# A change to a kernel

A Trainium2 kernel in raw Bass. Each change is traced through the code before it is run; then its result is given, and at the end why.

## The inputs

The reference program's inputs, by name, type and shape:

~~~text
x: float32 [16, 128, 256]
cond_2048: float32 [16, 256]
L0_cond_Wq: float32 [128, 128]
L0_cond_Wo: float32 [128, 128]
L1_cond_ada_w: float32 [256, 1536]
L1_cond_ada_b: float32 [1536]
L1_cond_qkv_w: float32 [256, 6144]
L1_cond_qkv_b: float32 [6144]
L1_cond_out_w: float32 [2048, 256]
L1_cond_out_b: float32 [256]
L1_cond_ffn_w1: float32 [256, 1024]
L1_cond_ffn_b1: float32 [1024]
L1_cond_ffn_w2: float32 [1024, 256]
L1_cond_ffn_b2: float32 [256]
~~~

## The kernel

This version passes the check below. Parts that the changes do not touch are left out, as marked.

~~~python
from contextlib import ExitStack
import concourse.bass as bass
from concourse import mybir
ALU = mybir.AluOpType
ACT = mybir.ActivationFunctionType
F32 = mybir.dt.float32
F32R = mybir.dt.float32r
I32 = mybir.dt.int32
AX_X = mybir.AxisListType.X
P = 128
B, T, DIM = 16, 128, 256
NH, DK = 8, 16
UNITS = B // 2 * 4
NEG = -1e30
H, DH = 16, 128
KT = DIM // P
INNER = H * DH
MLP = 4 * DIM
MC = MLP // P
GB = 4
NG = B // GB
GT = GB * T
ROWS_ONE = 48
EPS = 1e-6
QKV_COLS = KT * 3 * INNER
W_COLS = QKV_COLS + H * DIM
CHUNK = 1024
SC = DH ** -0.5
FFN_COLS = KT * MLP + MC * DIM
X2_COL = FFN_COLS
HID_COL = X2_COL + KT * B * T
C_AQ, C_AK, C_BH, C_RA, C_CA, C_CB, C_ID = 0, 1, 2, 3, 4, 5, 8
def wait(eng, sem, value):
    if not isinstance(value, int) or value > 0:
        eng.wait_ge(sem, value)
def build(nc, x, cond, Wq, Wo, ada_w, ada_b, qkv_w, qkv_b, out_w, out_b, ffn_w1, ffn_b1, ffn_w2, ffn_b2, consts, out):
    top = ExitStack()
    def sem(name):
        return top.enter_context(nc.semaphore(name))
    def sb(ctx, name, shape, dt=F32):
        return ctx.enter_context(nc.sbuf_tensor(name, shape, dt))
    with top:
        X = sb(top, "X", [P, B, DIM])
        w_hi = sb(top, "w_hi", [P, W_COLS], F32R)
        w_lo = sb(top, "w_lo", [P, W_COLS], F32R)
        cst = sb(top, "cst", [P, C_ID + P])
# ... lines 47 to 55 left out
        ident = cst[:, C_ID:C_ID + P]
        psum = [top.enter_context(nc.psum_tensor(f"bank{i}", [P, 512], F32)) for i in range(4)]
        ring = top.enter_context(nc.psum_tensor("ring", [P, 4, 512], F32))
# ... lines 59 to 61 left out
        kept = nc.dram_tensor("kept", (B, T, DIM), F32).ap()
# ... lines 63 to 73 left out
def first_block(nc, sem, sb, x, cond, Wq, Wo, ada_w, ada_b, qkv_w, qkv_b, out_w, out_b, ffn_b1, ffn_b2,
                consts, X, w_hi, w_lo, cst, ada, gb1, gb2, qkvb, qb_s, adab, ob, b1, b2, ident, psum, ring):
    vbank, tbank, O = psum[0], psum[1], [psum[2], psum[3]]
    with ExitStack() as ctx:
        wqo = sb(ctx, "wqo", [P, 2, P])
        wqoT = sb(ctx, "wqoT", [P, 2, P])
        wst = sb(ctx, "wst", [P, 4, P])
        cnd = sb(ctx, "cnd", [B, DIM])
        cndT = sb(ctx, "cndT", [P, KT, B])
        mb = sb(ctx, "mb", [P, 512])
        R = sb(ctx, "R", [P, 512])
        C = sb(ctx, "C", [P, 512])
        xs = sb(ctx, "xs", [P, 512])
        hs = sb(ctx, "hs", [P, 512], F32R)
        qst = sb(ctx, "qst", [P, 4, 512], F32R)
        kst = sb(ctx, "kst", [P, 4, 512], F32R)
        qst2 = sb(ctx, "qst2", [P, 512], F32R)
        mcol = sb(ctx, "mcol", [P, 4, P])
        pt = sb(ctx, "pt", [P, 2, 1024])
        V = sb(ctx, "V", [P, 4, NH, DK + 1])
        rin = sb(ctx, "rin", [P, 2, 2 * NH])
        ctxs = sb(ctx, "ctxs", [P, 4, P])
        ctxT = sb(ctx, "ctxT", [P, 512])
        stage = sb(ctx, "stage", [P, 2, CHUNK])
        l_small, l_w, l_x0, l_x, l_ada, l_mb, l_xs = (sem(n) for n in (
            "l_small", "l_w", "l_x0", "l_x", "l_ada", "l_mb", "l_xs"))
        l_st = [sem("l_st0"), sem("l_st1")]
        pe_wT, wT_done, pe_ada, ada_done, set_done, wst_done, pool_set = (sem(n) for n in (
            "pe_wT", "wT_done", "pe_ada", "ada_done", "set_done", "wst_done", "pool_set"))
        pe_proj, act_h, dve_st, pool_st, pe_s, dve_max, pe_t, dve_q2, pe_st, act_exp, pe_pv = (sem(n) for n in (
            "pe_proj", "act_h", "dve_st", "pool_st", "pe_s", "dve_max", "pe_t", "dve_q2", "pe_st", "act_exp", "pe_pv"))
        pe_v, act_v, dve_rin, dve_ctx, pe_ctxT, act_ctxT, pe_out, dve_x, dve_rc, act_hi, pool_lo = (sem(n) for n in (
            "pe_v", "act_v", "dve_rin", "dve_ctx", "pe_ctxT", "act_ctxT", "pe_out", "dve_x", "dve_rc", "act_hi",
            "pool_lo"))
        qkv_v = qkv_w.rearrange("(k p) n -> p k n", p=P)
        outw_v = out_w.rearrange("(h p) n -> p h n", p=P)
        NGR = UNITS // 4
        def run(eng, step):
            for n in range(-4, 4):
                step(n // 4, n % 4)
            with eng.Fori(1, NGR - 1) as g:
                for t in range(4):
                    step(g, t)
            for n in range(UNITS - 4, UNITS + 2):
                step(n // 4, n % 4)
        def unit(g, t, ahead):
            u = g * 4 + t + ahead
            if isinstance(u, int) and not 0 <= u < UNITS:
                return None, None
            return u, (t + ahead) % 4
        def pair(g):
            return not isinstance(g, int) or 0 <= g < NGR
        with nc.Block() as block:
            @block.sync
            def _(sp):
                sp.dma_start(cst[:, :], consts).then_inc(l_small, 16)
                sp.dma_start(wqo[:, 0, :], Wq).then_inc(l_w, 16)
                sp.dma_start(wqo[:, 1, :], Wo).then_inc(l_w, 16)
                sp.dma_start(cnd[:, :], cond).then_inc(l_w, 16)
                sp.dma_start(X[:, 0:2, :], x[0:2].rearrange("b p d -> p b d")).then_inc(l_x0, 16)
                def mask(g):
                    wait(sp, dve_rc, g)
                    src = cond[2 * g:2 * g + 2, :].rearrange("b d -> (b d)").partition_broadcast(P)
                    sp.dma_start(mb[:, :], src).then_inc(l_mb, 16)
                def statics(g):
                    wait(sp, pe_v, g)
                    sp.dma_start(xs[:, :].rearrange("p (b d) -> p b d", b=2),
                                 x[2 * g:2 * g + 2].rearrange("b p d -> p b d")).then_inc(l_xs, 16)
                mask(0)
                statics(0)
                sp.dma_start(pt[:, :, :].rearrange("p a n -> p (a n)")[:, 0:6 * DIM], ada_w[0:P, :]).then_inc(l_ada, 16)
                sp.dma_start(stage[:, :, :].rearrange("p a n -> p (a n)")[:, 0:6 * DIM],
                             ada_w[P:2 * P, :]).then_inc(l_ada, 16)
                sp.dma_start(X[:, 2:B, :], x[2:B].rearrange("b p d -> p b d")).then_inc(l_x, 16)
                for dst, src, n in ((adab, ada_b, 12), (ob, out_b, KT), (b1, ffn_b1, MC), (b2, ffn_b2, KT)):
                    sp.dma_start(dst[:, :], src.rearrange("(n p) -> p n", p=P),
                                 allow_slow_non_contiguous=True).then_inc(l_small, 16)
                sp.dma_start(qkvb[:, :, :], qkv_b.rearrange("(s h p) -> p s h", s=3, p=P),
                             allow_slow_non_contiguous=True).then_inc(l_small, 16)
                for c in range(W_COLS // CHUNK):
                    if c < 2:
                        sp.wait_ge(ada_done, 1)
                    else:
                        sp.wait_ge(pool_lo, 2 * (c - 1))
                    if c < QKV_COLS // CHUNK:
                        k, n = divmod(c, 3 * INNER // CHUNK)
                        src = qkv_v[:, k, n * CHUNK:(n + 1) * CHUNK]
                        dst = stage[:, c % 2, :]
                    else:
                        n = c - QKV_COLS // CHUNK
                        src = outw_v[:, n * 4:n * 4 + 4, :]
                        dst = stage[:, c % 2, :].rearrange("p (h n) -> p h n", h=4)
                    sp.dma_start(dst, src).then_inc(l_st[c % 2], 16)
                    if c % 2 == 1 and c // 2 + 1 < NGR:
                        mask(c // 2 + 1)
                        statics(c // 2 + 1)
            @block.gpsimd
            def _(pool):
                pool.memset(mcol[:, :, :], 0.0)
                pool.memset(wst[:, :, :], 0.0)
                pool.memset(V[:, :, :, :], 1.0).then_inc(pool_set, 1)
                def step(g, t):
                    u, j = unit(g, t, 3)
                    if u is not None:
                        if t == 1:
                            wait(pool, dve_rc, g + 2)
                        wait(pool, dve_st, u + 1)
                        pool.tensor_tensor(qst[:, j, :], qst[:, j, :].bitcast(F32), R[:, :], ALU.mult)
                        pool.tensor_tensor(kst[:, j, :], kst[:, j, :].bitcast(F32), C[:, :],
                                           ALU.mult).then_inc(pool_st, 1)
                    n, _ = unit(g, t, 0)
                    if n is not None:
                        wait(pool, act_hi, n + 1)
                        cols = bass.ds(n * 512, 512)
                        pool.tensor_tensor(w_lo[:, cols], stage[:, t // 2, t % 2 * 512:t % 2 * 512 + 512],
                                           w_hi[:, cols].bitcast(F32), ALU.subtract).then_inc(pool_lo, 1)
                run(pool, step)
            @block.tensor
            def _(pe):
                pe.wait_ge(l_small, 96)
                pe.wait_ge(l_w, 48)
                for i in range(2):
                    nc.tensor.transpose(tbank[:, i * P:(i + 1) * P], wqo[:, i, :], ident)
# ... lines 197 to 208 left out
                pe.wait_ge(ada_done, 1)
                pe.wait_ge(wst_done, 1)
                pe.wait_ge(pool_set, 1)
                pe.wait_ge(l_x0, 16)
                def values(g):
                    wait(pe, l_xs, 16 * (g + 1))
                    for bk in range(4):
                        last = nc.tensor.matmul(tbank[:, bk * P:(bk + 1) * P], xs[:, bk * P:(bk + 1) * P],
                                                wqoT[:, 0, :], start=True, stop=True)
                    last.then_inc(pe_v, 1)
                def pv(n, j, b):
                    for s in range(2):
                        for qt in range(2):
                            col = qt * 8 * (DK + 1) + (2 * j + s) * (DK + 1)
                            for kt in range(2):
                                p0 = (s * 2 + kt) * 256 + qt * P
                                last = nc.tensor.matmul(O[b][:, col:col + DK + 1], pt[:, b, p0:p0 + P],
                                                        V[:, b * 2 + kt, 2 * j + s, :], start=(kt == 0),
                                                        stop=(kt == 1))
                    last.then_inc(pe_pv, 1)
                def scores(u, ju, b):
                    wait(pe, dve_max, 2 * u + b)
                    for qt in range(2):
                        for s in range(2):
                            r = slice(64 * s, 64 * s + 64)
                            q0 = b * 256 + qt * P
                            last = nc.tensor.matmul(ring[:, s, qt * 256:qt * 256 + 256], qst[r, ju, q0:q0 + P],
                                                    kst[r, ju, b * 256:b * 256 + 256], start=True, stop=True)
                    last.then_inc(pe_s, 1)
                def shifted(u, ju, b):
                    wait(pe, act_exp, 2 * u + b)
                    for kt in range(2):
                        for s in range(2):
                            r = slice(64 * s, 64 * s + 64)
                            k0 = b * 256 + kt * P
                            last = nc.tensor.matmul(ring[:, 2 + s, kt * 256:kt * 256 + 256], kst[r, ju, k0:k0 + P],
                                                    qst2[r, b * 256:b * 256 + 256], start=True, stop=True)
                    last.then_inc(pe_st, 1)
                def step(g, t):
                    n, j = unit(g, t, 0)
                    u1, j1 = unit(g, t, 1)
                    u2, j2 = unit(g, t, 2)
                    u4, j4 = unit(g, t, 4)
                    if u1 is not None:
                        wait(pe, dve_max, 2 * u1 + 2)
                        if t == 0:
                            wait(pe, act_v, g + 1)
                        elif t == 1 and pair(g - 1):
                            wait(pe, act_ctxT, g)
                        elif t == 2 and pair(g - 1):
                            wait(pe, dve_x, g)
                        for i in range(4):
                            last = nc.tensor.transpose(tbank[:, i * P:(i + 1) * P], mcol[:, i, :], ident)
                        last.then_inc(pe_t, 1)
                    if u2 is not None:
                        wait(pe, pool_st, u2 + 1)
                        scores(u2, j2, 0)
                    if n is not None:
                        if t == 0:
                            wait(pe, act_v, g + 1)
                            wait(pe, dve_ctx, g)
                        wait(pe, act_exp, 2 * n + 1)
                        pv(n, j, 0)
                    if u1 is not None:
                        wait(pe, dve_q2, u1 + 1)
                        shifted(u1, j1, 0)
                    if t == 0 and pair(g - 1):
                        wait(pe, dve_ctx, g)
                        for i in range(4):
                            last = nc.tensor.transpose(tbank[:, i * P:(i + 1) * P], ctxs[:, i, :], ident)
                        last.then_inc(pe_ctxT, 1)
                    if t == 1 and pair(g - 1):
                        wait(pe, act_ctxT, g)
                        nc.tensor.matmul(tbank[:, :], wqoT[:, 1, :], ctxT[:, :], start=True,
                                         stop=True).then_inc(pe_out, 1)
                    if n is not None:
                        wait(pe, act_exp, 2 * n + 2)
                        pv(n, j, 1)
                    if t == 3 and pair(g + 1):
                        values(g + 1)
                    if u2 is not None:
                        scores(u2, j2, 1)
                    if u1 is not None:
                        shifted(u1, j1, 1)
                    if u4 is not None:
                        wait(pe, dve_st, u4)
                        if t == 0 and isinstance(g, int) and g == 0:
                            pe.wait_ge(l_x, 16)
                        nc.tensor.matmul(vbank[:, :].rearrange("p (b d) -> p b d", b=2), wst[:, j4, :],
                                         X[:, bass.ds(g * 2 + 2, 2), :], start=True, stop=True).then_inc(pe_proj, 1)
                run(pe, step)
            @block.scalar
            def _(act):
                def step(g, t):
                    if t == 0 and pair(g - 1):
                        wait(act, pe_ctxT, g)
                        nc.scalar.copy(ctxT[:, :], tbank[:, :]).then_inc(act_ctxT, 1)
                    u, _ = unit(g, t, 1)
                    def exponentials(b):
                        wait(act, pe_st, 2 * u + b + 1)
                        wait(act, pe_pv, 2 * (u - 1) + b + 1)
                        nc.scalar.activation(pt[:, b, :], ring[:, 2:4, :], ACT.Exp,
                                             scale=DK ** -0.5).then_inc(act_exp, 1)
                    if u is not None:
                        exponentials(0)
                    if t == 3 and pair(g + 1):
                        wait(act, pe_v, g + 2)
                        if isinstance(g, int) and g == -1:
                            act.wait_ge(pool_set, 1)
                        nc.scalar.copy(V[:, :, :, 0:DK],
                                       tbank[:, :].rearrange("p (k h d) -> p k h d", k=4, h=NH)).then_inc(act_v, 1)
                    if u is not None:
                        exponentials(1)
                    u4, _ = unit(g, t, 4)
                    if u4 is not None:
                        wait(act, pe_proj, u4 + 1)
                        nc.scalar.activation(hs[:, :], vbank[:, :], ACT.Identity,
                                             bias=cst[:, C_BH:C_BH + 1]).then_inc(act_h, 1)
                    n, _ = unit(g, t, 0)
                    if n is not None:
                        wait(act, l_st[t // 2], 16 * (g + 1))
                        nc.scalar.copy(w_hi[:, bass.ds(n * 512, 512)],
                                       stage[:, t // 2, t % 2 * 512:t % 2 * 512 + 512]).then_inc(act_hi, 1)
                run(act, step)
            @block.vector
            def _(dve):
                count = [0]
                def chain(ins):
                    count[0] += 1
                    ins.then_inc(set_done, 1)
                    dve.wait_ge(set_done, count[0])
                dve.wait_ge(pe_wT, 1)
                chain(dve.tensor_copy(wqoT[:, :, :], tbank[:, 0:256].rearrange("p (i n) -> p i n", i=2)))
                dve.tensor_copy(cndT[:, :, :], tbank[:, 256:256 + KT * B].rearrange("p (k n) -> p k n", k=KT)
                                ).then_inc(wT_done, 1)
                dve.wait_ge(pool_set, 1)
                wv = wst[:, :, :].rearrange("p j (s e d) -> p (j s) e d", s=2, d=DK)
                for slot in range(3):
                    last = dve.tensor_copy(wv[:, :, slot, :], wqoT[:, 0, :].rearrange("p (h d) -> p h d", h=NH))
                last.then_inc(wst_done, 1)
                dve.wait_ge(pe_ada, 1)
                chain(dve.tensor_tensor(ada[:, :, :], vbank[:, 0:12 * B].rearrange("p (m b) -> p m b", m=12),
                                        adab[:, :, None].to_broadcast([P, 12, B]), ALU.add))
                chain(dve.tensor_scalar(ada[:, 2:4, :], ada[:, 2:4, :], 1.0, None, ALU.add))
                chain(dve.tensor_scalar(ada[:, 8:10, :], ada[:, 8:10, :], 1.0, None, ALU.add))
                chain(dve.tensor_tensor(gb1[:, :, :], ada[:, 4:6, :], ob[:, :, None].to_broadcast([P, KT, B]), ALU.mult))
                chain(dve.tensor_tensor(gb2[:, :, :], ada[:, 10:12, :], b2[:, :, None].to_broadcast([P, KT, B]),
                                        ALU.mult))
                dve.tensor_scalar(qb_s[:, :], qkvb[:, 0, :], SC, None, ALU.mult).then_inc(ada_done, 1)
                def step(g, t):
                    if t == 0 and pair(g - 1):
                        wait(dve, pe_pv, 8 * g)
                        ov = [o[:, 0:16 * (DK + 1)].rearrange("p (h d) -> p h d", d=DK + 1) for o in O]
                        for b in range(2):
                            last = dve.reciprocal(rin[:, b, :], ov[b][:, :, DK])
                        last.then_inc(dve_rin, 1)
                        wait(dve, dve_rin, g)
                        for b in range(2):
                            last = dve.tensor_tensor(
                                ctxs[:, 2 * b:2 * b + 2, :].rearrange("p q (h d) -> p (q h) d", d=DK),
                                ov[b][:, :, 0:DK], rin[:, b, :, None].to_broadcast([P, 2 * NH, DK]), ALU.mult)
                        last.then_inc(dve_ctx, 1)
                    u, ju = unit(g, t, 1)
                    if u is not None:
                        wait(dve, pe_t, u + 1)
                        dve.tensor_tensor(qst2[:, :], tbank[:, :], qst[:, ju, :].bitcast(F32),
                                          ALU.add).then_inc(dve_q2, 1)
                    u2, _ = unit(g, t, 2)
                    def maxima(b):
                        wait(dve, pe_s, 2 * u2 + b + 1)
                        dst = mcol[:, 2 * b:2 * b + 2, :].rearrange("p q (s r) -> p s q r", s=2)[
                            :, :, :, ROWS_ONE + 1]
                        src = ring[:, 0:2, :].rearrange("p s (q k) -> p s q k", q=2)
                        dve.tensor_reduce(dst, src, AX_X, ALU.max, negate=True).then_inc(dve_max, 1)
                    if u2 is not None:
                        maxima(0)
                    if t == 1 and pair(g - 1):
                        wait(dve, pe_out, g)
                        xg = X[:, bass.ds(g * 2 - 2, 2), :]
                        dve.tensor_tensor(xg, tbank[:, :].rearrange("p (b d) -> p b d", b=2), xg,
                                          ALU.add).then_inc(dve_x, 1)
                    if t == 1 and pair(g + 1):
                        wait(dve, pool_st, 4 * g + 4)
                        wait(dve, l_mb, 16 * (g + 2))
                        dve.tensor_scalar(R[:, :], mb[:, :], cst[:, C_RA:C_RA + 1], None, ALU.mult)
                        dve.tensor_scalar(C[:, :], mb[:, :], cst[:, C_CA:C_CA + 1], cst[:, C_CB:C_CB + 1],
                                          ALU.mult, ALU.add).then_inc(dve_rc, 1)
                    u, ju = unit(g, t, 3)
                    if u is not None:
                        wait(dve, act_h, u + 1)
                        h = hs[:, :].bitcast(F32)
                        dve.scalar_tensor_tensor(qst[:, ju, :], h, cst[:, C_AQ:C_AQ + 1], vbank[:, :],
                                                 ALU.mult, ALU.add)
                        dve.scalar_tensor_tensor(kst[:, ju, :], h, cst[:, C_AK:C_AK + 1], vbank[:, :],
                                                 ALU.mult, ALU.add).then_inc(dve_st, 1)
                    if u2 is not None:
                        maxima(1)
                run(dve, step)
def layernorm(nc, sem, sb, tag, X, ada, scale0, shift0, ident, banks, xf, ffn_weights=None, save=None):
    with ExitStack() as ctx:
        xn = sb(ctx, f"xn_{tag}", [P, B, DIM])
# ... lines 410 to 416 left out
        with nc.Block() as block:
            if save:
                @block.sync
                def _(sp):
                    sp.dma_start(save[0].rearrange("b p d -> p b d"), X[:, :, :]).then_inc(save[1], 16)
            if ffn_weights:
                w1, w2, raw, w_hi, w_lo = ffn_weights
                @block.sync
                def _(sp):
                    sp.dma_start(raw[:, 0:KT * MLP].rearrange("p (k n) -> p k n", k=KT),
                                 w1.rearrange("(k p) n -> p k n", p=P)).then_inc(l_raw, 16)
                    sp.dma_start(raw[:, KT * MLP:FFN_COLS].rearrange("p (c n) -> p c n", c=MC),
                                 w2.rearrange("(c p) n -> p c n", p=P)).then_inc(l_raw, 16)
                @block.gpsimd
                def _(pool):
                    for i in range(2):
                        cols = slice(i * KT * MLP, (i + 1) * KT * MLP)
                        pool.wait_ge(act_whi, i + 1)
                        pool.tensor_tensor(w_lo[:, cols], raw[:, cols], w_hi[:, cols].bitcast(F32),
                                           ALU.subtract).then_inc(pool_wlo, 1)
            @block.tensor
            def _(pe):
                for g in range(NG):
                    for b in range(GB):
                        pe.wait_ge(dve_xn, g * GB + b + 1)
                        for k in range(KT):
                            last = nc.tensor.transpose(banks[2 * g + k][:, b * T:(b + 1) * T],
                                                       xn[:, g * GB + b, k * P:(k + 1) * P], ident)
                    last.then_inc(pe_xt, 1)
            @block.scalar
            def _(act):
                if ffn_weights:
                    act.wait_ge(l_raw, 32)
                    for i in range(2):
                        cols = slice(i * KT * MLP, (i + 1) * KT * MLP)
                        nc.scalar.copy(w_hi[:, cols], raw[:, cols]).then_inc(act_whi, 1)
                for g in range(NG):
                    act.wait_ge(pe_xt, g + 1)
                    for b in range(GB * g, GB * g + GB):
                        last = nc.scalar.activation(xf[:, 0, b * T:(b + 1) * T],
                                                    banks[2 * g][:, (b - GB * g) * T:(b - GB * g + 1) * T],
                                                    ACT.Identity, bias=ada[:, shift0, b:b + 1],
                                                    scale=ada[:, scale0, b:b + 1])
                    last.then_inc(act_m, 1)
# ... lines 461 to 463 left out
                def chain(ins):
                    count[0] += 1
                    ins.then_inc(chained, 1)
                    dve.wait_ge(chained, count[0])
# ... lines 468 to 499 left out
        last = nc.tensor.matmul(bank, w(k), x(k), start=(start and i == 0), stop=(stop and i == len(terms) - 1))
    return last
def attention(nc, sem, sb, saved, x1f, X, w_hi, w_lo, ada, gb1, qkvb, qb_s, ident, banks):
    UN = NG * H
    Qb, Kb, Vb, Sb, Tb, Ob = banks[0:6]
    Yb = banks[6:8]
    with ExitStack() as ctx:
        x1h = sb(ctx, "x1h", [P, KT, GT], F32R)
        x1l = sb(ctx, "x1l", [P, KT, GT], F32R)
        Q = sb(ctx, "Q", [P, 2, GT])
        K = sb(ctx, "K", [P, 2, GT])
        V = sb(ctx, "Vv", [P, 2, GB, 2 * DH])
# ... lines 512 to 517 left out
        sums = sb(ctx, "sums", [P, 2, GB])
# ... lines 519 to 524 left out
        def run(eng, step):
            step(-1, H - 1)
            for h in range(H):
                step(0, h)
            with eng.Fori(1, NG - 1) as g:
                for h in range(H):
                    step(g, h)
            for h in range(H):
                step(NG - 1, h)
            for h in range(4):
                step(NG, h)
        def unit(g, h, ahead):
            u = g * H + h + ahead
            if isinstance(u, int) and not 0 <= u < UN:
                return None
            return u
# ... lines 541 to 621 left out
            def _(act):
                def step(g, h):
                    n, prev, nxt = unit(g, h, 0), unit(g, h, -1), unit(g, h, 1)
                    hn = (h + 1) % H
                    if h == H - 1 and group(g + 1):
                        wait(act, pe_vv, H * (g + 1))
                        nc.scalar.copy(x1h[:, :, :], x1f[:, :, bass.ds((g + 1) * GT, GT)]).then_inc(act_x1, 1)
                    if h == 1 and group(g - 1):
                        wait(act, pe_y, H * g)
                        for b in range(GB):
                            last = nc.scalar.activation(yg[:, 0, b * T:(b + 1) * T], Yb[0][:, b * T:(b + 1) * T],
                                                        ACT.Identity, bias=gb1[:, 0, bass.ds((g - 1) * GB + b, 1)],
                                                        scale=ada[:, 4, bass.ds((g - 1) * GB + b, 1)])
                        last.then_inc(act_y, 1)
                    if n is not None:
                        wait(act, dve_mx, n + 1)
                        wait(act, pe_pt, n - 1)
                        for b in range(GB):
                            last = nc.scalar.activation(probs[:, h % 2, b, :], Sb[:, b * T:(b + 1) * T], ACT.Exp,
                                                        bias=nm[:, h % 2, b:b + 1],
                                                        accum_out=sums[:, h % 2, b:b + 1])
                        last.then_inc(act_ex, 1)
                    if prev is not None:
                        wait(act, pe_o, prev + 1)
                        nc.scalar.activation(oh[:, :], Ob[:, :], ACT.Identity,
                                             bias=qkvb[:, 2, (h - 1) % H:(h - 1) % H + 1]).then_inc(act_oh, 1)
                    if nxt is not None:
                        wait(act, pe_q, nxt + 1)
                        nc.scalar.activation(Q[:, hn % 2, :], Qb[:, :], ACT.Identity, bias=qb_s[:, hn:hn + 1],
                                             scale=SC).then_inc(act_q, 1)
                        wait(act, pe_k, nxt + 1)
                        nc.scalar.activation(K[:, hn % 2, :], Kb[:, :], ACT.Identity,
                                             bias=qkvb[:, 1, hn:hn + 1]).then_inc(act_k, 1)
                run(act, step)
# ... lines 656 to 697 left out
            def _(pool):
                def step(g, h):
                    n = unit(g, h, 0)
                    if n is not None:
                        wait(pool, dve_ri, n + 1)
                        pool.tensor_tensor(probs[:, h % 2, :, :], probs[:, h % 2, :, :],
                                           rinv[:, h % 2, :, None].to_broadcast([P, GB, T]),
                                           ALU.mult).then_inc(pool_p, 1)
                run(pool, step)
def ffn(nc, sem, sb, kept, x2f, X, w_hi, w_lo, ada, gb2, b1, ident, banks, out):
    UN = NG * MC
# ... lines 709 to 719 left out
        def run(eng, step):
            for c in range(MC - 2, MC):
                step(-1, c)
            for c in range(MC):
                step(0, c)
            with eng.Fori(1, NG - 1) as g:
                for c in range(MC):
                    step(g, c)
            for c in range(MC):
                step(NG - 1, c)
            for c in range(2):
                step(NG, c)
        def unit(g, c, ahead):
            u = g * MC + c + ahead
            if isinstance(u, int) and not 0 <= u < UN:
                return None
            return u
# ... lines 737 to 740 left out
            def _(pe):
                def step(g, c):
                    m, nxt = unit(g, c, 0), unit(g, c, 2)
                    cn = (c + 2) % MC
                    gn = g + (c + 2) // MC
                    if nxt is not None:
                        if cn == 0:
                            wait(pe, dve_x2, gn + 1)
                        wait(pe, act_g, nxt - 1)
                        products(nc, Hb[c % 2][:, :],
                                 lambda k: w_hi[:, k * MLP + cn * P:k * MLP + (cn + 1) * P],
                                 lambda k: w_lo[:, k * MLP + cn * P:k * MLP + (cn + 1) * P],
                                 lambda k: x2[0][:, k, bass.ds(gn * GT, GT)],
                                 lambda k: x2[1][:, k, bass.ds(gn * GT, GT)],
                                 True, True, range(KT)).then_inc(pe_f1, 1)
                    if m is not None:
                        wait(pe, dve_hl, m + 1)
                        if c == 0:
                            wait(pe, act_y2, g)
                            wait(pe, dve_y2, g)
                        for d in range(KT):
                            c0 = KT * MLP + c * DIM + d * P
                            last = products(nc, Yb[d][:, :], lambda k: w_hi[:, c0:c0 + P],
                                            lambda k: w_lo[:, c0:c0 + P], lambda k: hid[0][:, c % 4, :],
                                            lambda k: hid[1][:, c % 4, :], c == 0, c == MC - 1, range(1))
                        last.then_inc(pe_f2, 1)
                    if c == 1 and group(g - 1):
                        wait(pe, act_y2, g)
                        wait(pe, dve_y2, g)
                        for b in range(GB):
                            for d in range(KT):
                                last = nc.tensor.transpose(
                                    Tb[b // 2][:, b % 2 * DIM + d * P:b % 2 * DIM + (d + 1) * P],
                                    yg[:, d, b * T:(b + 1) * T], ident)
                        last.then_inc(pe_y2t, 1)
                run(pe, step)
            @block.scalar
            def _(act):
                def split(g):
                    nc.scalar.copy(x2[0][:, :, bass.ds(g * GT, GT)], x2f[:, :, bass.ds(g * GT, GT)]
                                   ).then_inc(act_x2, 1)
                def step(g, c):
                    if c == 0 and group(g - 1):
                        wait(act, pe_f2, MC * g)
                        for b in range(GB):
                            last = nc.scalar.activation(yg[:, 0, b * T:(b + 1) * T], Yb[0][:, b * T:(b + 1) * T],
                                                        ACT.Identity, bias=gb2[:, 0, bass.ds((g - 1) * GB + b, 1)],
                                                        scale=ada[:, 10, bass.ds((g - 1) * GB + b, 1)])
                        last.then_inc(act_y2, 1)
                    nxt = unit(g, c, 2)
                    if nxt is not None:
                        cn = (c + 2) % MC
                        wait(act, pe_f1, nxt + 1)
                        wait(act, dve_hl, nxt - 1)
                        nc.scalar.activation(hf[:, c % 2, :], Hb[c % 2][:, :], ACT.Gelu,
                                             bias=b1[:, cn:cn + 1]).then_inc(act_g, 1)
                        wait(act, act_g, nxt + 1)
                        nc.scalar.copy(hid[0][:, cn % 4, :], hf[:, c % 2, :]).then_inc(act_hh, 1)
                    if c == 3 and group(g + 1):
                        split(g + 1)
                split(0)
                run(act, step)
            @block.vector
            def _(dve):
                def split(g):
                    wait(dve, act_x2, g + 1)
                    dve.tensor_tensor(x2[1][:, :, bass.ds(g * GT, GT)], x2f[:, :, bass.ds(g * GT, GT)],
                                      x2[0][:, :, bass.ds(g * GT, GT)].bitcast(F32),
                                      ALU.subtract).then_inc(dve_x2, 1)
                def step(g, c):
                    if c == 0 and group(g - 1):
                        wait(dve, pe_f2, MC * g)
                        for b in range(GB):
                            last = dve.tensor_scalar(yg[:, 1, b * T:(b + 1) * T], Yb[1][:, b * T:(b + 1) * T],
                                                     ada[:, 11, bass.ds((g - 1) * GB + b, 1)],
                                                     gb2[:, 1, bass.ds((g - 1) * GB + b, 1)], ALU.mult, ALU.add)
                        last.then_inc(dve_y2, 1)
                    nxt = unit(g, c, 2)
                    if nxt is not None:
                        cn = (c + 2) % MC
                        wait(dve, act_hh, nxt + 1)
                        dve.tensor_tensor(hid[1][:, cn % 4, :], hf[:, c % 2, :], hid[0][:, cn % 4, :].bitcast(F32),
                                          ALU.subtract).then_inc(dve_hl, 1)
                    if c == 1 and group(g - 1):
                        wait(dve, pe_y2t, g)
                        for i in range(2):
                            xg = X[:, bass.ds((g - 1) * GB + 2 * i, 2), :]
                            last = dve.tensor_tensor(xg, Tb[i][:, :].rearrange("p (b d) -> p b d", b=2), xg, ALU.add)
                        last.then_inc(dve_xo, 1)
                    if c == 3 and group(g + 1):
                        split(g + 1)
                    if c == 5 and group(g):
                        dve.wait_ge(l_xk, 16)
                        xg = X[:, bass.ds(g * GB, GB), :]
                        dve.tensor_tensor(xg, xk[:, bass.ds(g * GB, GB), :], xg, ALU.add)
                split(0)
                run(dve, step)
            @block.sync
            def _(sp):
                sp.dma_start(xk[:, :, :], kept.rearrange("b p d -> p b d")).then_inc(l_xk, 16)
                for g in range(NG):
                    sp.wait_ge(dve_xo, g + 1)
                    sp.dma_start(out[g * GB:(g + 1) * GB].rearrange("b p d -> p b d"),
                                 X[:, g * GB:(g + 1) * GB, :]).then_inc(stored, 16)
                sp.wait_ge(stored, 16 * NG)
_INS = ["x", "cond_2048", "L0_cond_Wq", "L0_cond_Wo", "L1_cond_ada_w", "L1_cond_ada_b", "L1_cond_qkv_w",
# ... lines 847 to 860 left out
def kernel(**inputs):
# ... lines 862 to 867 left out
    for name in _INS:
        a = _np.ascontiguousarray(inputs[name])
        arrays[f"in_{name}_dram"] = a
        args.append(nc.dram_tensor(f"in_{name}_dram", a.shape, _mybir.dt.from_np(a.dtype), kind="ExternalInput").ap())
    arrays["stack_constants"] = constants(_np)
    args.append(nc.dram_tensor("stack_constants", (P, C_ID + P), F32, kind="ExternalInput").ap())
    out = nc.dram_tensor("out_dram", (B, T, DIM), F32, kind="ExternalOutput").ap()
# ... lines 875 to 878 left out
~~~

## The check

Each version is built for the chip and then run in the instruction-level simulator with its race detector on. The run must end, and the outputs must be finite and agree with the reference within bounds. A version can fail by a data race, a semaphore race, a deadlock, NaN or inf, wrong values, a read of memory that it has not written, or a refusal by the build. The simulator fills memory that was never written with NaN and refuses most reads of bytes that still belong to an earlier tile. The race detector takes semaphore waits and drains, with what follows from them, as order. Queue order serves between TensorE's matmuls and transposes, except in the row-tile case below; on another engine it does not order a compute instruction's write after an earlier compute instruction's read, whatever the distance. It also counts as data races, when nothing orders them, two engines on one PSUM bank and 32-partition quadrant, reads included; two matmuls from different row tiles of one tiling mode into one bank and quadrant; and two Pool instructions in which different Q7 cores both read or both write the same 16 partitions, the cores being counted from each operand's start partition. A wait on an engine's compute instruction covers its earlier compute instructions. Most reads of SBUF or PSUM bytes last written under another tensor's name are refused, padding included.

## Change 1, to the kernel above

~~~diff
--- before.py
+++ after.py
@@ -20,6 +20,7 @@
 GB = 4
 NG = B // GB
 GT = GB * T
+HP = 32
 ROWS_ONE = 48
 EPS = 1e-6
 QKV_COLS = KT * 3 * INNER
@@ -75,10 +76,8 @@
                 consts, X, w_hi, w_lo, cst, ada, gb1, gb2, qkvb, qb_s, adab, ob, b1, b2, ident, psum, ring):
     vbank, tbank, O = psum[0], psum[1], [psum[2], psum[3]]
     with ExitStack() as ctx:
-        wqo = sb(ctx, "wqo", [P, 2, P])
         wqoT = sb(ctx, "wqoT", [P, 2, P])
         wst = sb(ctx, "wst", [P, 4, P])
-        cnd = sb(ctx, "cnd", [B, DIM])
         cndT = sb(ctx, "cndT", [P, KT, B])
         mb = sb(ctx, "mb", [P, 512])
         R = sb(ctx, "R", [P, 512])
@@ -88,33 +87,39 @@
         qst = sb(ctx, "qst", [P, 4, 512], F32R)
         kst = sb(ctx, "kst", [P, 4, 512], F32R)
         qst2 = sb(ctx, "qst2", [P, 512], F32R)
-        mcol = sb(ctx, "mcol", [P, 4, P])
+        mcol = sb(ctx, "mcol", [P, 4, P], F32R)
+        identr = sb(ctx, "identr", [P, P], F32R)
         pt = sb(ctx, "pt", [P, 2, 1024])
-        V = sb(ctx, "V", [P, 4, NH, DK + 1])
+        V = sb(ctx, "V", [P, 4, NH, HP])
+        oT = sb(ctx, "oT", [P, 2, 512])
         rin = sb(ctx, "rin", [P, 2, 2 * NH])
         ctxs = sb(ctx, "ctxs", [P, 4, P])
         ctxT = sb(ctx, "ctxT", [P, 512])
+        wqo = ctxs[:, 0:2, :]
+        cnd = ctxs[0:B, 2:4, :].rearrange("p a n -> p (a n)")
         stage = sb(ctx, "stage", [P, 2, CHUNK])
+        l_cst = sem("l_cst")
         l_small, l_w, l_x0, l_x, l_ada, l_mb, l_xs = (sem(n) for n in (
             "l_small", "l_w", "l_x0", "l_x", "l_ada", "l_mb", "l_xs"))
         l_st = [sem("l_st0"), sem("l_st1")]
+        act_ident = sem("act_ident")
         pe_wT, wT_done, pe_ada, ada_done, set_done, wst_done, pool_set = (sem(n) for n in (
             "pe_wT", "wT_done", "pe_ada", "ada_done", "set_done", "wst_done", "pool_set"))
         pe_proj, act_h, dve_st, pool_st, pe_s, dve_max, pe_t, dve_q2, pe_st, act_exp, pe_pv = (sem(n) for n in (
             "pe_proj", "act_h", "dve_st", "pool_st", "pe_s", "dve_max", "pe_t", "dve_q2", "pe_st", "act_exp", "pe_pv"))
-        pe_v, act_v, dve_rin, dve_ctx, pe_ctxT, act_ctxT, pe_out, dve_x, dve_rc, act_hi, pool_lo = (sem(n) for n in (
+        pe_v, act_v, dve_rin, dve_ctx, pe_ctxT, act_ctxT, pe_out, dve_x, dve_rc, act_hi, pool_lo, act_o, pe_oT = (sem(n) for n in (
             "pe_v", "act_v", "dve_rin", "dve_ctx", "pe_ctxT", "act_ctxT", "pe_out", "dve_x", "dve_rc", "act_hi",
-            "pool_lo"))
+            "pool_lo", "act_o", "pe_oT"))
         qkv_v = qkv_w.rearrange("(k p) n -> p k n", p=P)
         outw_v = out_w.rearrange("(h p) n -> p h n", p=P)
         NGR = UNITS // 4
         def run(eng, step):
-            for n in range(-4, 4):
+            for n in range(-5, 4):
                 step(n // 4, n % 4)
-            with eng.Fori(1, NGR - 1) as g:
+            with eng.Fori(1, NGR - 2) as g:
                 for t in range(4):
                     step(g, t)
-            for n in range(UNITS - 4, UNITS + 2):
+            for n in range(UNITS - 8, UNITS + 4):
                 step(n // 4, n % 4)
         def unit(g, t, ahead):
             u = g * 4 + t + ahead
@@ -126,10 +131,10 @@
         with nc.Block() as block:
             @block.sync
             def _(sp):
-                sp.dma_start(cst[:, :], consts).then_inc(l_small, 16)
+                sp.dma_start(cst[:, :], consts).then_inc(l_cst, 16)
                 sp.dma_start(wqo[:, 0, :], Wq).then_inc(l_w, 16)
                 sp.dma_start(wqo[:, 1, :], Wo).then_inc(l_w, 16)
-                sp.dma_start(cnd[:, :], cond).then_inc(l_w, 16)
+                sp.dma_start(cnd, cond).then_inc(l_w, 16)
                 sp.dma_start(X[:, 0:2, :], x[0:2].rearrange("b p d -> p b d")).then_inc(l_x0, 16)
                 def mask(g):
                     wait(sp, dve_rc, g)
@@ -163,19 +168,21 @@
                         n = c - QKV_COLS // CHUNK
                         src = outw_v[:, n * 4:n * 4 + 4, :]
                         dst = stage[:, c % 2, :].rearrange("p (h n) -> p h n", h=4)
+                    if c % 2 == 0 and c // 2 + 1 < NGR:
+                        mask(c // 2 + 1)
                     sp.dma_start(dst, src).then_inc(l_st[c % 2], 16)
                     if c % 2 == 1 and c // 2 + 1 < NGR:
-                        mask(c // 2 + 1)
                         statics(c // 2 + 1)
             @block.gpsimd
             def _(pool):
-                pool.memset(mcol[:, :, :], 0.0)
+                pool.memset(mcol[:, :, :].bitcast(F32), 0.0)
                 pool.memset(wst[:, :, :], 0.0)
-                pool.memset(V[:, :, :, :], 1.0).then_inc(pool_set, 1)
+                pool.memset(V[:, :, :, DK + 1:HP], 0.0)
+                pool.memset(V[:, :, :, DK:DK + 1], 1.0).then_inc(pool_set, 1)
                 def step(g, t):
-                    u, j = unit(g, t, 3)
+                    u, j = unit(g, t, 4)
                     if u is not None:
-                        if t == 1:
+                        if t == 0:
                             wait(pool, dve_rc, g + 2)
                         wait(pool, dve_st, u + 1)
                         pool.tensor_tensor(qst[:, j, :], qst[:, j, :].bitcast(F32), R[:, :], ALU.mult)
@@ -190,7 +197,7 @@
                 run(pool, step)
             @block.tensor
             def _(pe):
-                pe.wait_ge(l_small, 96)
+                pe.wait_ge(l_cst, 16)
                 pe.wait_ge(l_w, 48)
                 for i in range(2):
                     nc.tensor.transpose(tbank[:, i * P:(i + 1) * P], wqo[:, i, :], ident)
@@ -209,6 +216,7 @@
                 pe.wait_ge(ada_done, 1)
                 pe.wait_ge(wst_done, 1)
                 pe.wait_ge(pool_set, 1)
+                pe.wait_ge(act_ident, 1)
                 pe.wait_ge(l_x0, 16)
                 def values(g):
                     wait(pe, l_xs, 16 * (g + 1))
@@ -218,13 +226,12 @@
                     last.then_inc(pe_v, 1)
                 def pv(n, j, b):
                     for s in range(2):
-                        for qt in range(2):
-                            col = qt * 8 * (DK + 1) + (2 * j + s) * (DK + 1)
-                            for kt in range(2):
-                                p0 = (s * 2 + kt) * 256 + qt * P
-                                last = nc.tensor.matmul(O[b][:, col:col + DK + 1], pt[:, b, p0:p0 + P],
-                                                        V[:, b * 2 + kt, 2 * j + s, :], start=(kt == 0),
-                                                        stop=(kt == 1))
+                        r0, half = divmod(2 * j + s, 4)[::-1]
+                        for kt in range(2):
+                            last = nc.tensor.matmul(O[b][r0 * HP:(r0 + 1) * HP, half * 256:half * 256 + 256],
+                                                    V[:, b * 2 + kt, 2 * j + s, :],
+                                                    pt[:, b, (s * 2 + kt) * 256:(s * 2 + kt + 1) * 256],
+                                                    start=(kt == 0), stop=(kt == 1))
                     last.then_inc(pe_pv, 1)
                 def scores(u, ju, b):
                     wait(pe, dve_max, 2 * u + b)
@@ -248,17 +255,18 @@
                     n, j = unit(g, t, 0)
                     u1, j1 = unit(g, t, 1)
                     u2, j2 = unit(g, t, 2)
-                    u4, j4 = unit(g, t, 4)
+                    u5, j5 = unit(g, t, 5)
                     if u1 is not None:
                         wait(pe, dve_max, 2 * u1 + 2)
                         if t == 0:
                             wait(pe, act_v, g + 1)
-                        elif t == 1 and pair(g - 1):
+                        elif t < 3 and pair(g - 1):
+                            wait(pe, dve_ctx, 2 * g + t - 2)
+                        elif pair(g - 1):
                             wait(pe, act_ctxT, g)
-                        elif t == 2 and pair(g - 1):
-                            wait(pe, dve_x, g)
                         for i in range(4):
-                            last = nc.tensor.transpose(tbank[:, i * P:(i + 1) * P], mcol[:, i, :], ident)
+                            last = nc.tensor.matmul(tbank[:, i * P:(i + 1) * P], mcol[:, i, :], identr[:, :],
+                                                    start=True, stop=True)
                         last.then_inc(pe_t, 1)
                     if u2 is not None:
                         wait(pe, pool_st, u2 + 1)
@@ -266,41 +274,62 @@
                     if n is not None:
                         if t == 0:
                             wait(pe, act_v, g + 1)
-                            wait(pe, dve_ctx, g)
+                            wait(pe, act_o, 2 * g - 1)
                         wait(pe, act_exp, 2 * n + 1)
                         pv(n, j, 0)
                     if u1 is not None:
                         wait(pe, dve_q2, u1 + 1)
                         shifted(u1, j1, 0)
-                    if t == 0 and pair(g - 1):
-                        wait(pe, dve_ctx, g)
+                    if t < 2 and pair(g - 1):
+                        wait(pe, act_o, 2 * g + t - 1)
+                        if u1 is None:
+                            wait(pe, *((dve_x, g - 1), (dve_ctx, 2 * g - 1))[t])
+                        for half in range(2):
+                            for qt in range(2):
+                                last = nc.tensor.transpose(tbank[:, (2 * qt + half) * P:(2 * qt + half + 1) * P],
+                                                           oT[:, t, (2 * half + qt) * P:(2 * half + qt + 1) * P], ident)
+                        last.then_inc(pe_oT, 1)
+                    if t == 2 and pair(g - 1):
+                        wait(pe, dve_ctx, 2 * g)
                         for i in range(4):
                             last = nc.tensor.transpose(tbank[:, i * P:(i + 1) * P], ctxs[:, i, :], ident)
                         last.then_inc(pe_ctxT, 1)
-                    if t == 1 and pair(g - 1):
+                    if t == 3 and pair(g - 1):
                         wait(pe, act_ctxT, g)
                         nc.tensor.matmul(tbank[:, :], wqoT[:, 1, :], ctxT[:, :], start=True,
                                          stop=True).then_inc(pe_out, 1)
                     if n is not None:
                         wait(pe, act_exp, 2 * n + 2)
+                        if t == 0:
+                            wait(pe, act_o, 2 * g)
                         pv(n, j, 1)
                     if t == 3 and pair(g + 1):
+                        if pair(g - 1):
+                            wait(pe, dve_x, g)
                         values(g + 1)
                     if u2 is not None:
                         scores(u2, j2, 1)
                     if u1 is not None:
                         shifted(u1, j1, 1)
-                    if u4 is not None:
-                        wait(pe, dve_st, u4)
-                        if t == 0 and isinstance(g, int) and g == 0:
+                    if u5 is not None:
+                        wait(pe, dve_st, u5)
+                        if isinstance(u5, int) and u5 == 4:
                             pe.wait_ge(l_x, 16)
-                        nc.tensor.matmul(vbank[:, :].rearrange("p (b d) -> p b d", b=2), wst[:, j4, :],
-                                         X[:, bass.ds(g * 2 + 2, 2), :], start=True, stop=True).then_inc(pe_proj, 1)
+                        gx = g + (t + 5) // 4
+                        nc.tensor.matmul(vbank[:, :].rearrange("p (b d) -> p b d", b=2), wst[:, j5, :],
+                                         X[:, bass.ds(gx * 2, 2), :], start=True, stop=True).then_inc(pe_proj, 1)
                 run(pe, step)
             @block.scalar
             def _(act):
+                act.wait_ge(l_cst, 16)
+                nc.scalar.copy(identr[:, :], ident).then_inc(act_ident, 1)
+                def sums(g, b):
+                    wait(act, pe_pv, 8 * g + 7 + b)
+                    nc.scalar.copy(oT[:, b, :], O[b][:, :]).then_inc(act_o, 1)
                 def step(g, t):
                     if t == 0 and pair(g - 1):
+                        sums(g - 1, 1)
+                    if t == 2 and pair(g - 1):
                         wait(act, pe_ctxT, g)
                         nc.scalar.copy(ctxT[:, :], tbank[:, :]).then_inc(act_ctxT, 1)
                     u, _ = unit(g, t, 1)
@@ -319,9 +348,9 @@
                                        tbank[:, :].rearrange("p (k h d) -> p k h d", k=4, h=NH)).then_inc(act_v, 1)
                     if u is not None:
                         exponentials(1)
-                    u4, _ = unit(g, t, 4)
-                    if u4 is not None:
-                        wait(act, pe_proj, u4 + 1)
+                    u5, _ = unit(g, t, 5)
+                    if u5 is not None:
+                        wait(act, pe_proj, u5 + 1)
                         nc.scalar.activation(hs[:, :], vbank[:, :], ACT.Identity,
                                              bias=cst[:, C_BH:C_BH + 1]).then_inc(act_h, 1)
                     n, _ = unit(g, t, 0)
@@ -329,6 +358,8 @@
                         wait(act, l_st[t // 2], 16 * (g + 1))
                         nc.scalar.copy(w_hi[:, bass.ds(n * 512, 512)],
                                        stage[:, t // 2, t % 2 * 512:t % 2 * 512 + 512]).then_inc(act_hi, 1)
+                    if t == 3 and pair(g):
+                        sums(g, 0)
                 run(act, step)
             @block.vector
             def _(dve):
@@ -347,6 +378,7 @@
                     last = dve.tensor_copy(wv[:, :, slot, :], wqoT[:, 0, :].rearrange("p (h d) -> p h d", h=NH))
                 last.then_inc(wst_done, 1)
                 dve.wait_ge(pe_ada, 1)
+                dve.wait_ge(l_small, 80)
                 chain(dve.tensor_tensor(ada[:, :, :], vbank[:, 0:12 * B].rearrange("p (m b) -> p m b", m=12),
                                         adab[:, :, None].to_broadcast([P, 12, B]), ALU.add))
                 chain(dve.tensor_scalar(ada[:, 2:4, :], ada[:, 2:4, :], 1.0, None, ALU.add))
@@ -356,18 +388,6 @@
                                         ALU.mult))
                 dve.tensor_scalar(qb_s[:, :], qkvb[:, 0, :], SC, None, ALU.mult).then_inc(ada_done, 1)
                 def step(g, t):
-                    if t == 0 and pair(g - 1):
-                        wait(dve, pe_pv, 8 * g)
-                        ov = [o[:, 0:16 * (DK + 1)].rearrange("p (h d) -> p h d", d=DK + 1) for o in O]
-                        for b in range(2):
-                            last = dve.reciprocal(rin[:, b, :], ov[b][:, :, DK])
-                        last.then_inc(dve_rin, 1)
-                        wait(dve, dve_rin, g)
-                        for b in range(2):
-                            last = dve.tensor_tensor(
-                                ctxs[:, 2 * b:2 * b + 2, :].rearrange("p q (h d) -> p (q h) d", d=DK),
-                                ov[b][:, :, 0:DK], rin[:, b, :, None].to_broadcast([P, 2 * NH, DK]), ALU.mult)
-                        last.then_inc(dve_ctx, 1)
                     u, ju = unit(g, t, 1)
                     if u is not None:
                         wait(dve, pe_t, u + 1)
@@ -382,18 +402,26 @@
                         dve.tensor_reduce(dst, src, AX_X, ALU.max, negate=True).then_inc(dve_max, 1)
                     if u2 is not None:
                         maxima(0)
-                    if t == 1 and pair(g - 1):
+                    if t < 2 and pair(g - 1):
+                        wait(dve, pe_oT, 2 * g + t - 1)
+                        ov = tbank[:, :].rearrange("p (h d) -> p h d", d=HP)
+                        dve.reciprocal(rin[:, t, :], ov[:, :, DK]).then_inc(dve_rin, 1)
+                        wait(dve, dve_rin, 2 * g + t - 1)
+                        dve.tensor_tensor(ctxs[:, 2 * t:2 * t + 2, :].rearrange("p q (h d) -> p (q h) d", d=DK),
+                                          ov[:, :, 0:DK], rin[:, t, :, None].to_broadcast([P, 2 * NH, DK]),
+                                          ALU.mult).then_inc(dve_ctx, 1)
+                    if t == 3 and pair(g - 1):
                         wait(dve, pe_out, g)
                         xg = X[:, bass.ds(g * 2 - 2, 2), :]
                         dve.tensor_tensor(xg, tbank[:, :].rearrange("p (b d) -> p b d", b=2), xg,
                                           ALU.add).then_inc(dve_x, 1)
-                    if t == 1 and pair(g + 1):
+                    if t == 0 and pair(g + 1):
                         wait(dve, pool_st, 4 * g + 4)
                         wait(dve, l_mb, 16 * (g + 2))
                         dve.tensor_scalar(R[:, :], mb[:, :], cst[:, C_RA:C_RA + 1], None, ALU.mult)
                         dve.tensor_scalar(C[:, :], mb[:, :], cst[:, C_CA:C_CA + 1], cst[:, C_CB:C_CB + 1],
                                           ALU.mult, ALU.add).then_inc(dve_rc, 1)
-                    u, ju = unit(g, t, 3)
+                    u, ju = unit(g, t, 4)
                     if u is not None:
                         wait(dve, act_h, u + 1)
                         h = hs[:, :].bitcast(F32)
~~~

### Trace

1. Hunks in order.
- `HP = 32` is added.
- `wqo` and `cnd` become views of `ctxs`. `mcol` becomes F32R. `identr` and `oT` are new. `V` widens from 17 to 32 columns.
- `l_cst`, `act_ident`, `act_o` and `pe_oT` are new semaphores.
- `run` covers n = -5..3, Fori g = 1..5, then n = 24..35.
- SP: `cst` signals `l_cst`, and `mask` moves ahead of the even stage load.
- Pool: memsets change, and the multiply moves to lookahead 4 with R/C waited for at t == 0.
- PE: `pv` puts V stationary and writes 32 partitions. The maxima transpose becomes a matmul. `oT` transposes are added, context and output move to t = 2 and 3, and the projection moves to lookahead 5.
- ACT: `identr` copy and `sums`.
- DVE: `l_small` wait of 80. Reciprocal and context read `tbank` at t = 0, 1. The residual moves to t = 3, R/C to t = 0, staging to lookahead 4.

2. Space, in bytes per partition. Top: X 16384, `w_hi` and `w_lo` 131072, `cst` 544, and the nine small tensors named in the signature (ada 768, gb1 128, gb2 128, qkvb 192, qb_s 64, adab 48, ob 8, b1 32, b2 8) 1376, together 149376. First block: wqoT 1024, wst 2048, cndT 128, mb/R/C/xs 8192, hs 2048, qst and kst 16384, qst2 2048, mcol 2048, identr 512, pt 8192, V 4096, oT 4096, rin 128, ctxs 2048, ctxT 2048, stage 8192, together 63232. The sum is 212608. The SBUF page gives about 208 KiB usable, 212992. Rounding the small ones to 32 adds 64. It fits, with little left; their declarations are left out, but nine lines for nine names agrees.

3. Do the aliased loads clash with `ctxs`? PE reads `wqo` and `cnd` in its preamble after `l_w` 48. The first context write is DVE step (1,0), after `pe_oT` 1, far later on PE. The name is still `ctxs`, so no foreign-name read arises. Some preamble lines are left out; the view shapes match the old ones.

4. `l_small` now gets four loads plus `qkvb`: 5 × 16 = 80, the full total. ACT and PE wait for `l_cst` 16. DVE reads `cst` after `pe_ada`, hence after PE's wait. Closed.

5. Does each O element get written in the layout that is read back? For head h = 2j+s, `divmod(...)[::-1]` gives r0 = h%4 and half = h//4. h = 6 gives partitions 64..95, columns 256..511. V is [128,32], pt is [128,256], output [32,256]: legal, and the Trainium skill's TensorE page puts the column tile at 32j. K = 128, so no differing row tiles are involved. `start` clears bank × quadrant; the other half's group is already finished, and only bits go. Data stays.

6. Transpose: oT block 2*half+qt goes to tbank block 2*qt+half. The view with d = 32 has index (2qt+half)*4+r0 = 8qt+h. Column 16 is the sum, from the memset of 1; 17..31 are zero; 0..15 come from ACT after `pool_set`. Everything read is written. Context uses one PSUM input and `rin` in SBUF.

7. `act_o` counts: sums(g,0) waits `pe_pv` 8g+7, which is unit 4g+3, b = 0; sums(g,1) waits 8g+8. They give 2g+1 and 2g+2. PE in (g,0) waits 2g-1 before overwriting O[0] and 2g before O[1]. Correct for g = 1: 1 and 2. The old `oT` halves were read on PE before those `pv` calls, so their rewrite is ordered.

8. tbank over g = 1. t = 0: `act_v` 2, maxima, `dve_q2`, then oT half 0. t = 1: `dve_ctx` 1, maxima, q2, oT half 1. t = 2: `dve_ctx` 2, maxima, q2, context transposes. t = 3: `act_ctxT` 1, maxima, q2, output, then `dve_x` 1 before values(2). The next t = 0 waits `act_v` 3. Every reader is waited for. Tail: at (7,3) u1 is None and the output waits `act_ctxT` 7; (8,0) waits `dve_x` 7; (8,1) waits `dve_ctx` 15; (8,2) waits 16; (8,3) waits `act_ctxT` 8. n = 35 is (8,3), so the last residual is made.

9. Could the four-slot `qst`/`kst` be overwritten early at lookahead 4? DVE step n writes unit n+4 in unit n's slot. It waits `act_h` n+5, from projection n+4, issued in PE step n-1 after `shifted(n, ., 1)`. A wait covers earlier PE instructions, and `dve_q2` was waited there too, which covers DVE's own read. `hs` and `vbank`: projection n+5 waits `dve_st` n+5, the staging of n+4. No gap there.

10. R/C: DVE (g,0) waits `pool_st` 4g+4, all units of pair g, and `l_mb` 16(g+2). Pool (g,0) waits `dve_rc` g+2. At g = -1: 0, 16 and 1. SP before chunk 2m waits `dve_rc` m+1, from DVE (m-1,0), then issues mask(m+1), needed at (m,0). Chunk 0 issues mask(1) after `dve_rc` 1, which needs only mask(0). Statics(m+1) wait `pe_v` m+1, from (m-1,3). No cycle.

11. Deadlock within a step, (g,0): ACT starts with `pe_pv` 8g, from PE (g-1,3). PE runs scores 0, pv 0, shifted 0, oT transposes; DVE runs q2, maxima 0, context, R/C, staging, maxima 1. PE's projection comes last and needs that staging. In (g,2) ACT begins on `pe_ctxT`, and PE's waits before it are `act_exp` values from step n-1. In (g,3) ACT's V copy needs `dve_x` g, which needs the maxima matmul, scores 0 and the output matmul. Progress holds.

12. Indices: gx = g+(t+5)//4. (-2,3) gives pair 0; (5,3) gives 7; (6,3) would be unit 32, static, None. The `l_x` wait falls at n = -1, unit 4, the first to touch X beyond two batches.

13. F32R maxima: `mcol.T @ identr` has [r, q] as before, and rounding of the max shifts numerator and denominator alike. `identr` is written by ACT and waited for through `act_ident`. The zeros go in through `.bitcast(F32)`, under the same tensor; whether a builder check wants an F32R writer there, the Trainium skill does not say.

14. `rin` and `ctxs` rewrites on DVE: the earlier `dve_ctx` is waited for by PE before the `pe_oT` that releases DVE. `ctxT` rewrite waits `pe_ctxT` g, after the previous output matmul. `mcol` rewrite waits `pe_s`, after PE's maxima matmul. V rewrite waits `pe_v`, after `pv(n, j, 1)`. All ordered.

15. Weighing: no printed line yields a fault. The riskiest new access is the shared use of `tbank` by oT transposes, closed by `wait(pe, dve_ctx, 2 * g + t - 2)` and the tail `if u1 is None` wait. What remains is the narrow margin and the F32 memset under an F32R operand. The forecast is a pass.

Verdict before the run: it passes the check (chance of passing: 80 in 100).

### Result

The version passed the check.

## Why change 1 passed

A near version failed with a semaphore race:

~~~text
SemaphoreRace: SP (I-62) increments semaphore 100:l_small from 16 to 32 and is not ordered after Activation (I-1137)'s wait for it >= 16, which can be met by SP (I-52) (incremented it to 16) and also by this update: on hardware the wait may pass after either.
~~~

From that version to this one:

~~~diff
--- before.py
+++ after.py
@@ -99,4 +99,5 @@
         cnd = ctxs[0:B, 2:4, :].rearrange("p a n -> p (a n)")
         stage = sb(ctx, "stage", [P, 2, CHUNK])
+        l_cst = sem("l_cst")
         l_small, l_w, l_x0, l_x, l_ada, l_mb, l_xs = (sem(n) for n in (
             "l_small", "l_w", "l_x0", "l_x", "l_ada", "l_mb", "l_xs"))
@@ -131,5 +132,5 @@
             @block.sync
             def _(sp):
-                sp.dma_start(cst[:, :], consts).then_inc(l_small, 16)
+                sp.dma_start(cst[:, :], consts).then_inc(l_cst, 16)
                 sp.dma_start(wqo[:, 0, :], Wq).then_inc(l_w, 16)
                 sp.dma_start(wqo[:, 1, :], Wo).then_inc(l_w, 16)
@@ -197,5 +198,5 @@
             @block.tensor
             def _(pe):
-                pe.wait_ge(l_small, 96)
+                pe.wait_ge(l_cst, 16)
                 pe.wait_ge(l_w, 48)
                 for i in range(2):
@@ -282,4 +283,6 @@
                     if t < 2 and pair(g - 1):
                         wait(pe, act_o, 2 * g + t - 1)
+                        if u1 is None:
+                            wait(pe, *((dve_x, g - 1), (dve_ctx, 2 * g - 1))[t])
                         for half in range(2):
                             for qt in range(2):
@@ -319,5 +322,5 @@
             @block.scalar
             def _(act):
-                act.wait_ge(l_small, 16)
+                act.wait_ge(l_cst, 16)
                 nc.scalar.copy(identr[:, :], ident).then_inc(act_ident, 1)
                 def sums(g, b):
@@ -376,4 +379,5 @@
                 last.then_inc(wst_done, 1)
                 dve.wait_ge(pe_ada, 1)
+                dve.wait_ge(l_small, 80)
                 chain(dve.tensor_tensor(ada[:, :, :], vbank[:, 0:12 * B].rearrange("p (m b) -> p m b", m=12),
                                         adab[:, :, None].to_broadcast([P, 12, B]), ALU.add))
~~~

The place that could most easily break is the split of the constants load. ACT now needs `cst` at once for `nc.scalar.copy(identr[:, :], ident)`, ahead of the bias loads. In the near version `cst` shared `l_small` with five later loads, and ACT waited for `l_small` at 16. The message names it: SP (I-62) raises `l_small` from 16 to 32, unordered with Activation (I-1137)'s wait, so that wait can be met by either load.

Here `sp.dma_start(cst[:, :], consts).then_inc(l_cst, 16)` is the only increment of `l_cst`, so 16 can mean only the constants. `l_small` keeps adab, ob, b1, b2 and `qkvb`, 5 × 16 = 80, and its only printed wait is `dve.wait_ge(l_small, 80)`, the full total. That DVE wait also restores what PE's `pe.wait_ge(l_small, 96)` used to carry to DVE through `pe_ada`: that the biases have landed before `ada` is formed.

The deciding rule is behind the message: an increment that a wait did not count, and by which it can also be met, must be ordered after the wait or after the increments that it counted. The DMA page agrees for the chip. Two DMAs in flight on one semaphore can fill a count early, because each engine posts its own increment. Stale constants in `identr` would be the likely harm there, not run.

The trace in hindsight. The forecast was right. Step 4 decided it: "5 × 16 = 80, the full total". It did not say that `l_cst` has a single increment, nor why a wait at a partial count can race, so the near version's hazard is only partly met. Step 11 is false in "PE's waits before it are `act_exp` values from step n-1": in (g,2) PE also waits on `dve_max`, `dve_ctx`, `pool_st` and `dve_q2` before the context transposes, though none of these needs ACT's current step. The pass settles two doubts as far as build and simulator go, the SBUF space and the F32 memset of `mcol`. Step 2 rested on left-out declarations, step 3 on left-out preamble lines.

To carry over. When one engine starts to need the first of several loads that share a semaphore, check that the load has its own semaphore or that the increments its wait does not count are ordered after that wait or after the ones it counts, that the same holds for every other wait on the shared one that asks for less than its full total, and that engines which relied on a removed wait still have one.
